# Expert FFN rewritten from dense evaluation to top-2 routing through per-expert row queues in DRAM, with run-time choice of expert and row block

A Trainium2 kernel in Tile, reviewed for correctness before it was run.

## The reference

~~~python
import numpy as np
import jax
import jax.numpy as jnp
def _softmax(x, axis=-1):
    return jax.nn.softmax(x, axis=axis)
def _gelu(x):
    return jax.nn.gelu(x, approximate=True)
def _silu(x):
    return jax.nn.silu(x)
def _sigmoid(x):
    return jax.nn.sigmoid(x)
def _layernorm(x, axis=-1, eps=1e-05):
    m = jnp.mean(x, axis=axis, keepdims=True)
    v = jnp.var(x, axis=axis, keepdims=True)
    return (x - m) / jnp.sqrt(v + eps)
def _scatter_add(tgt, idx, src, axis=0):
    return tgt.at[idx].add(src)
def _segment_sum(src, seg, n):
    return jax.ops.segment_sum(src, seg, n)
kernel_name = 'mk_gnn_ffn_d1_gnn_r16_0bcf02'
def setup_inputs(seed: int=0):
    np.random.seed(seed)
    _w = jnp.asarray
    def _rec_inputs():
        import jax
        import jax.numpy as jnp
        _gk = jax.random.key(seed)
        x = -0.0002117 + 1 * jax.random.normal(jax.random.fold_in(_gk, 1), (6250, 256), jnp.float32)
        _s = jax.random.randint(jax.random.fold_in(_gk, 2), (50000,), 0, 6250, jnp.int32)
        _d = jax.random.randint(jax.random.fold_in(_gk, 3), (50000,), 0, 6250, jnp.int32)
        _loop = jnp.arange(6250, dtype=jnp.int32)
        src = jnp.concatenate([_s, _d, _loop])
        dst = jnp.concatenate([_d, _s, _loop])
        _o = jnp.argsort(dst, stable=True)
        src = src[_o]
        dst = dst[_o]
        return (x, src, dst)
    x, src, dst = _rec_inputs()
    def _L0_gnn_setup():
        import jax, jax.numpy as jnp
        import numpy as np
        N_NODES = 6250
        N_EDGES = 100000
        IN_FEATS = 256
        OUT_FEATS = 256
        key = jax.random.key(seed)
        k1, k2, k3, k4, k5, k6 = jax.random.split(key, 6)
        h = jax.random.normal(k1, (N_NODES, IN_FEATS), dtype=jnp.float32)
        norm = jax.random.uniform(k2, (N_NODES, 1), dtype=jnp.float32)
        W = jax.random.normal(k3, (OUT_FEATS, IN_FEATS), dtype=jnp.float32) * (1.0 / np.sqrt(IN_FEATS))
        b = jax.random.normal(k4, (OUT_FEATS,), dtype=jnp.float32) * 0.01
        src = jax.random.randint(k5, (N_EDGES,), 0, N_NODES, dtype=jnp.int32)
        dst = jax.random.randint(k6, (N_EDGES,), 0, N_NODES, dtype=jnp.int32)
        return {'h': h, 'norm': norm, 'W': W, 'b': b, 'src': src, 'dst': dst}
    _L0_gnn_all = _L0_gnn_setup()
    _L0_gnn_in = {k: v for k, v in _L0_gnn_all.items() if k in ('W', 'b')}
    del _L0_gnn_all
    def _L0_ffn_setup():
        import jax, jax.numpy as jnp
        import numpy as np
        B, S, D, H, E, K = (8, 512, 256, 1024, 8, 2)
        key = jax.random.key(seed)
        ks = jax.random.split(key, 7)
        s_in = 1.0 / np.sqrt(D)
        s_hid = 1.0 / np.sqrt(H)
        return {'x': jax.random.normal(ks[0], (B, S, D), dtype=jnp.float32), 'Wg': jax.random.uniform(ks[1], (E, D), jnp.float32, -s_in, s_in), 'bg': jax.random.uniform(ks[2], (E,), jnp.float32, -s_in, s_in), 'W1': jax.random.uniform(ks[3], (E, H, D), jnp.float32, -s_in, s_in), 'b1': jax.random.uniform(ks[4], (E, H), jnp.float32, -s_in, s_in), 'W2': jax.random.uniform(ks[5], (E, D, H), jnp.float32, -s_hid, s_hid), 'b2': jax.random.uniform(ks[6], (E, D), jnp.float32, -s_hid, s_hid)}
    _L0_ffn_all = _L0_ffn_setup()
    _L0_ffn_in = {k: v for k, v in _L0_ffn_all.items() if k in ('Wg', 'bg', 'W1', 'b1', 'W2', 'b2')}
    del _L0_ffn_all
    return {'x': x, 'src': src, 'dst': dst, 'L0_gnn_W': _L0_gnn_in['W'], 'L0_gnn_b': _L0_gnn_in['b'], 'L0_ffn_Wg': _L0_ffn_in['Wg'], 'L0_ffn_bg': _L0_ffn_in['bg'], 'L0_ffn_W1': _L0_ffn_in['W1'], 'L0_ffn_b1': _L0_ffn_in['b1'], 'L0_ffn_W2': _L0_ffn_in['W2'], 'L0_ffn_b2': _L0_ffn_in['b2']}
def reference(x, src, dst, L0_gnn_W, L0_gnn_b, L0_ffn_Wg, L0_ffn_bg, L0_ffn_W1, L0_ffn_b1, L0_ffn_W2, L0_ffn_b2):
    import jax
    import jax.numpy as jnp
    def _L0_gnn_ref(h, norm, W, b, src, dst):
        import jax, jax.numpy as jnp
        import numpy as np
        N_NODES = 6250
        N_EDGES = 100000
        IN_FEATS = 256
        OUT_FEATS = 256
        x = h @ W.T + b
        x = norm * x
        msg = x[src]
        agg = jax.ops.segment_sum(msg, dst, num_segments=h.shape[0])
        return agg * norm
    def _L0_ffn_ref(x, Wg, bg, W1, b1, W2, b2):
        import jax, jax.numpy as jnp
        import numpy as np
        B, S, D, H, E, K = (8, 512, 256, 1024, 8, 2)
        gate_scores = jnp.einsum('bsd,ed->bse', x, Wg) + bg
        topk_scores, topk_idx = jax.lax.top_k(gate_scores, K)
        topk_probs = jax.nn.softmax(topk_scores, axis=-1)
        combine = jnp.sum(topk_probs[..., None] * jax.nn.one_hot(topk_idx, E, dtype=x.dtype), axis=-2)
        out = jnp.zeros_like(x)
        for e in range(E):
            h = jax.nn.relu(jnp.einsum('bsd,hd->bsh', x, W1[e]) + b1[e])
            y = jnp.einsum('bsh,dh->bsd', h, W2[e]) + b2[e]
            out = out + combine[..., e:e + 1] * y
        return out
    deg = jnp.maximum(jax.ops.segment_sum(jnp.ones(dst.shape, jnp.float32), dst, num_segments=6250), 1.0)
    deg_isqrt = deg ** (-0.5)
    x = x + _L0_gnn_ref(_layernorm(x, axis=-1), deg_isqrt[:, None], L0_gnn_W, L0_gnn_b, src, dst)
    x = x + _L0_ffn_ref(_layernorm(x, axis=-1)[None], L0_ffn_Wg, L0_ffn_bg, L0_ffn_W1, L0_ffn_b1, L0_ffn_W2, L0_ffn_b2)[0]
    return x
~~~

## The kernel before

This version passed the check below.

~~~python
from contextlib import ExitStack
import concourse.bass as bass
import concourse.tile as tile
from concourse import mybir
from concourse._compat import with_exitstack
F32 = mybir.dt.float32
BF16 = mybir.dt.bfloat16
I32 = mybir.dt.int32
U32 = mybir.dt.uint32
AF = mybir.ActivationFunctionType
OP = mybir.AluOpType
PSUM = bass.MemoryType.PSUM
DRAM = bass.MemoryType.DRAM
P = 128
N = 6250
NT = 49
NP = NT * P
LAST = N - (NT - 1) * P
D = 256
E = 106250
NC = 831
PADS = NC * P - E
NE = 8
H = 1024
HB = H // P
EPS = 1e-5
COPIES = 3
AHEAD = 12
HC = 16
@with_exitstack
def gnn_ffn(ctx: ExitStack, tc: tile.TileContext, x, srcT, dstT, gW, gb, Wg, bg, W1, b1, W2, b2, out):
    nc = tc.nc
    consts = ctx.enter_context(tc.tile_pool(name="consts", bufs=1))
    dram = ctx.enter_context(tc.tile_pool(name="dram", bufs=1, space=DRAM))
    table = dram.tile([NP, D], F32, name="table")
    sums = [dram.tile([NP + P, D], F32, name=f"sums{k}") for k in range(COPIES)]
    src = consts.tile([P, NC], I32, name="src")
    dst = consts.tile([P, NC], I32, name="dst")
    nc.sync.dma_start(dst, dstT)
    nc.sync.dma_start(src, srcT)
    jp = consts.tile([P, P], I32, name="jp")
    nc.gpsimd.iota(jp, pattern=[[1, P]], base=0, channel_multiplier=-1)
    col_i = consts.tile([P, P], I32, name="col_i")
    nc.gpsimd.iota(col_i, pattern=[[1, P]], base=0, channel_multiplier=0)
    spare_i = consts.tile([P, 1], I32, name="spare_i")
    nc.gpsimd.iota(spare_i, pattern=[[0, 1]], base=NP, channel_multiplier=1)
    ident = consts.tile([P, P], F32, name="ident")
    nc.vector.tensor_scalar(ident, jp, 0.0, None, op0=OP.is_equal)
    before = consts.tile([P, P], F32, name="before")
    nc.vector.tensor_scalar(before, jp, 0.0, None, op0=OP.is_lt)
    col_f = consts.tile([P, P], F32, name="col_f")
    nc.vector.tensor_copy(col_f, col_i)
    col_b = consts.tile([P, P], BF16, name="col_b")
    nc.vector.tensor_copy(col_b, col_i)
    spare = consts.tile([P, 1], F32, name="spare")
    nc.vector.tensor_copy(spare, spare_i)
    ones = consts.tile([1, P], F32, name="ones")
    nc.vector.memset(ones, 1.0)
    xr = consts.tile([P, NT, D], F32, name="xr")
    nc.vector.memset(xr[96:P, NT - 1, :], 0.0)
    for t in range(0, NT, 7):
        full = min(7, NT - 1 - t)
        nc.sync.dma_start(xr[:, t:t + full, :],
                          x[t * P:(t + full) * P, :].rearrange("(t p) d -> p t d", p=P))
    nc.sync.dma_start(xr[:LAST, NT - 1, :], x[(NT - 1) * P:N, :])
    gw = consts.tile([P, 2, D], F32, name="gw")
    nc.scalar.dma_start(gw, gW.rearrange("(k p) o -> p k o", p=P))
    gbs = consts.tile([1, D], F32, name="gbs")
    nc.scalar.dma_start(gbs, gb)
    wg = consts.tile([P, 2, NE], F32, name="wg")
    nc.scalar.dma_start(wg, Wg.rearrange("(k p) e -> p k e", p=P))
    bgs = consts.tile([P, NE], F32, name="bgs")
    nc.scalar.dma_start(bgs, bg.to_broadcast([P, NE]))
    b1s = consts.tile([P, NE * HB], F32, name="b1s")
    nc.scalar.dma_start(b1s, b1)
    b2s = consts.tile([NE, D], F32, name="b2s")
    nc.scalar.dma_start(b2s, b2)
    wts = ctx.enter_context(tc.tile_pool(name="wts", bufs=2))
    w1t, w2t = {}, {}
    def load_expert(e):
        w1t[e] = wts.tile([P, 2, H], F32, name="w1")
        nc.scalar.dma_start(w1t[e], W1[e].rearrange("(k p) h -> p k h", p=P))
        w2t[e] = wts.tile([P, HB, D], F32, name="w2")
        nc.scalar.dma_start(w2t[e], W2[e].rearrange("(k p) d -> p k d", p=P))
    load_expert(0)
    norm = consts.tile([P, NT], F32, name="norm")
    def rsqrt(pool, y, v, shape):
        r = pool.tile(shape, F32, name="rs")
        nc.scalar.activation(r, v, AF.Sqrt)
        nc.vector.reciprocal(y, r)
        s = pool.tile(shape, F32, name="rs2")
        nc.vector.tensor_mul(s, y, y)
        nc.vector.tensor_mul(s, s, v)
        nc.vector.tensor_scalar(s, s, -0.5, 1.5, op0=OP.mult, op1=OP.add)
        nc.vector.tensor_mul(y, y, s)
    def layernorm_stats(pool, tiles, n):
        mv = pool.tile([P, n, 2], F32, name="mv")
        for i, t in enumerate(tiles):
            st = pool.tile([P, 6], F32, name="st")
            nc.vector.bn_stats(st, xr[:, t, :])
            nc.vector.bn_aggr(mv[:, i, :], st)
        v = pool.tile([P, n], F32, name="v")
        nc.vector.tensor_scalar(v, mv[:, :, 1], EPS, None, op0=OP.add)
        rstd = pool.tile([P, n], F32, name="rstd")
        rsqrt(pool, rstd, v, [P, n])
        return mv, rstd
    def normalise(pool, t, i, mv, rstd):
        h = pool.tile([P, D], F32, name="h")
        nc.vector.tensor_scalar(h, xr[:, t, :], mv[:, i, 0:1], rstd[:, i:i + 1],
                                op0=OP.subtract, op1=OP.mult)
        return h
    with (tc.tile_pool(name="deg", bufs=2) as deg, tc.tile_pool(name="lin", bufs=2) as lin,
          tc.tile_pool(name="degp", bufs=1, space=PSUM) as degp,
          tc.tile_pool(name="linp", bufs=2, space=PSUM) as linp):
        zero = deg.tile([P, 10, D], F32, name="zero", bufs=1)
        nc.gpsimd.memset(zero, 0.0)
        for s in sums:
            for t in range(0, NT + 1, 10):
                nc.scalar.dma_start(s[t * P:(t + 10) * P, :].rearrange("(t p) d -> p t d", p=P), zero)
        part = deg.tile([P, NC], I32, name="part", bufs=1)
        hi = deg.tile([P, NC], BF16, name="hi", bufs=1)
        nc.vector.tensor_scalar(part, dst, 7, None, op0=OP.arith_shift_right)
        nc.vector.tensor_copy(hi, part)
        part2 = deg.tile([P, NC], I32, name="part2", bufs=1)
        lo = deg.tile([P, NC], BF16, name="lo", bufs=1)
        nc.vector.tensor_scalar(part2, dst, P - 1, None, op0=OP.bitwise_and)
        nc.vector.tensor_copy(lo, part2)
        count = degp.tile([P, NT], F32, name="count")
        for c0 in range(0, NC, HC):
            n = min(HC, NC - c0)
            ol = deg.tile([P, HC, P], BF16, name="ol")
            nc.vector.tensor_tensor(ol[:, :n, :], col_b[:, None, :].to_broadcast([P, n, P]),
                                    lo[:, c0:c0 + n].unsqueeze(2).to_broadcast([P, n, P]), op=OP.is_equal)
            oh = deg.tile([P, HC, NT], BF16, name="oh")
            nc.vector.tensor_tensor(oh[:, :n, :], col_b[:, None, :NT].to_broadcast([P, n, NT]),
                                    hi[:, c0:c0 + n].unsqueeze(2).to_broadcast([P, n, NT]), op=OP.is_equal)
            for i in range(n):
                nc.tensor.matmul(count, ol[:, i, :], oh[:, i, :], start=(c0 + i == 0), stop=(c0 + i == NC - 1))
        degs = deg.tile([P, NT], F32, name="degs", bufs=1)
        nc.vector.tensor_scalar(degs, count, 1.0, None, op0=OP.max)
        rsqrt(deg, norm, degs, [P, NT])
        for g in range(0, NT, 7):
            mv, rstd = layernorm_stats(lin, range(g, g + 7), 7)
            y = lin.tile([P, 7, D], F32, name="y")
            for i in range(7):
                h = normalise(lin, g + i, i, mv, rstd)
                pt = linp.tile([P, 2, P], F32, name="pt")
                for k in range(2):
                    nc.tensor.transpose(pt[:, k, :], h[:, k * P:(k + 1) * P], ident)
                hT = lin.tile([P, 2, P], F32, name="hT")
                nc.scalar.activation(hT, pt, AF.Copy)
                py = linp.tile([P, D], F32, name="py")
                nc.tensor.matmul(py, ones, gbs, start=True, stop=False)
                for k in range(2):
                    nc.tensor.matmul(py, hT[:, k, :], gw[:, k, :], start=False, stop=(k == 1))
                nc.scalar.activation(y[:, i, :], py, AF.Copy, scale=norm[:, g + i:g + i + 1])
            nc.sync.dma_start(table[g * P:(g + 7) * P, :].rearrange("(t p) d -> p t d", p=P), y)
    with (tc.tile_pool(name="edge", bufs=4) as edge,
          tc.tile_pool(name="edgep", bufs=3, space=PSUM) as edgep):
        dstf = edge.tile([P, NC], F32, name="dstf", bufs=1)
        nc.vector.tensor_copy(dstf, dst)
        rows, same, index = {}, {}, {}
        def gather(c):
            rows[c] = edge.tile([P, D], F32, name="rows", bufs=AHEAD + 4)
            nc.gpsimd.indirect_dma_start(
                out=rows[c], out_offset=None, in_=table[:, :],
                in_offset=bass.IndirectOffsetOnAxis(ap=src[:, c:c + 1], axis=0))
        def compare(c0, n):
            pd = edgep.tile([P, 4, P], F32, name="pd", bufs=2)
            for i in range(n):
                nc.tensor.transpose(pd[:, i, :], dstf[:, c0 + i:c0 + i + 1].to_broadcast([P, P]), ident)
            sm = edge.tile([P, 4, P], F32, name="sm")
            earlier = edge.tile([P, 4], F32, name="earlier")
            scr = edge.tile([P, P], F32, name="scr")
            for i in range(n):
                nc.vector.tensor_scalar(sm[:, i, :], pd[:, i, :], dstf[:, c0 + i:c0 + i + 1], None,
                                        op0=OP.is_equal)
                nc.vector.scalar_tensor_tensor(scr, sm[:, i, :], 1.0, before, op0=OP.mult, op1=OP.mult,
                                               accum_out=earlier[:, i:i + 1])
            first = edge.tile([P, 4], F32, name="first")
            nc.vector.tensor_scalar(first[:, :n], earlier[:, :n], 0.0, None, op0=OP.is_equal)
            away = edge.tile([P, 4], F32, name="away")
            nc.vector.tensor_scalar(away[:, :n], dstf[:, c0:c0 + n], spare, None, op0=OP.subtract)
            nc.vector.tensor_mul(away[:, :n], away[:, :n], first[:, :n])
            ix = edge.tile([P, 4], I32, name="ix")
            nc.vector.tensor_scalar(ix[:, :n], away[:, :n], spare, None, op0=OP.add)
            for i in range(n):
                same[c0 + i] = sm[:, i, :]
                index[c0 + i] = ix[:, i:i + 1]
        def scatter(c):
            ps = edgep.tile([P, D], F32, name="ps")
            nc.tensor.matmul(ps, same.pop(c), rows.pop(c), start=True, stop=True)
            o = edge.tile([P, D], F32, name="o", bufs=8)
            nc.scalar.activation(o, ps, AF.Copy)
            nc.gpsimd.indirect_dma_start(
                out=sums[c % COPIES][:, :],
                out_offset=bass.IndirectOffsetOnAxis(ap=index.pop(c), axis=0),
                in_=o, in_offset=None, compute_op=OP.add)
        for c in range(AHEAD):
            gather(c)
        compare(0, 4)
        for c in range(NC):
            if c % 4 == 0 and c + 4 < NC:
                compare(c + 4, min(4, NC - c - 4))
            if c + AHEAD < NC:
                gather(c + AHEAD)
            scatter(c)
    big = ctx.enter_context(tc.tile_pool(name="big", bufs=1))
    work = ctx.enter_context(tc.tile_pool(name="work", bufs=2))
    ffnp = ctx.enter_context(tc.tile_pool(name="ffnp", bufs=2, space=PSUM))
    xT = big.tile([P, 2, NP], F32, name="xT")
    comb = big.tile([P, NT, NE], F32, name="comb")
    groups = [range(g, min(g + 4, NT)) for g in range(0, NT, 4)]
    def mix(tiles):
        n, t0 = len(tiles), tiles[0]
        for u in range(0, n, 2):
            m = min(2, n - u)
            ag = [work.tile([P, 2, D], F32, name=f"ag{k}") for k in range(COPIES)]
            for k in range(COPIES):
                nc.sync.dma_start(ag[k][:, :m, :], sums[k][(t0 + u) * P:(t0 + u + m) * P, :]
                                  .rearrange("(t p) d -> p t d", p=P))
            for k in range(1, COPIES):
                nc.vector.tensor_add(ag[0][:, :m, :], ag[0][:, :m, :], ag[k][:, :m, :])
            for i in range(m):
                t = t0 + u + i
                nc.vector.scalar_tensor_tensor(xr[:, t, :], ag[0][:, i, :], norm[:, t:t + 1], xr[:, t, :],
                                               op0=OP.mult, op1=OP.add)
        mv, rstd = layernorm_stats(work, tiles, n)
        sc = work.tile([P, n, NE], F32, name="sc")
        for i, t in enumerate(tiles):
            h = normalise(work, t, i, mv, rstd)
            pt = ffnp.tile([P, 2, P], F32, name="pt")
            for k in range(2):
                nc.tensor.transpose(pt[:, k, :], h[:, k * P:(k + 1) * P], ident)
            nc.vector.tensor_copy(xT[:, :, t * P:(t + 1) * P], pt)
            pg = ffnp.tile([P, NE], F32, name="pt")
            for k in range(2):
                nc.tensor.matmul(pg, xT[:, k, t * P:(t + 1) * P], wg[:, k, :], start=(k == 0), stop=(k == 1))
            nc.vector.tensor_add(sc[:, i, :], pg, bgs)
        mx = work.tile([P, n, NE], F32, name="mx")
        ix = work.tile([P, n, NE], U32, name="ix")
        for i in range(n):
            nc.vector.max(mx[:, i, :], sc[:, i, :])
            nc.vector.max_index(ix[:, i, :], mx[:, i, :], sc[:, i, :])
        ixf = work.tile([P, n, 2], F32, name="ixf")
        nc.vector.tensor_copy(ixf, ix[:, :, 0:2])
        ex = work.tile([P, n], F32, name="ex")
        nc.vector.tensor_sub(ex, mx[:, :, 1], mx[:, :, 0])
        nc.scalar.activation(ex, ex, AF.Exp)
        pr = work.tile([P, n, 2], F32, name="pr")
        nc.vector.tensor_scalar(pr[:, :, 1], ex, 1.0, None, op0=OP.add)
        nc.vector.reciprocal(pr[:, :, 0], pr[:, :, 1])
        nc.vector.tensor_mul(pr[:, :, 1], ex, pr[:, :, 0])
        for i, t in enumerate(tiles):
            second = work.tile([P, NE], F32, name="second")
            for j, o in ((0, comb[:, t, :]), (1, second)):
                nc.vector.tensor_scalar(o, col_f[:, :NE], ixf[:, i, j:j + 1], pr[:, i, j:j + 1],
                                        op0=OP.is_equal, op1=OP.mult)
            nc.vector.tensor_add(comb[:, t, :], comb[:, t, :], second)
            pc = ffnp.tile([NE, P], F32, name="pt")
            nc.tensor.transpose(pc, comb[:, t, :], ident)
            cT = work.tile([NE, P], F32, name="cT")
            nc.vector.tensor_copy(cT, pc)
            pb = ffnp.tile([P, D], F32, name="py")
            nc.tensor.matmul(pb, cT, b2s, start=True, stop=True)
            nc.vector.tensor_add(xr[:, t, :], pb, xr[:, t, :])
    def up(e, tiles):
        n = len(tiles) * P
        c0 = tiles[0] * P
        hT = work.tile([P, HB, 512], F32, name="hid")
        for b in range(HB):
            ph = ffnp.tile([P, 512], F32, name="ph", bufs=3)
            for k in range(2):
                nc.tensor.matmul(ph[:, :n], w1t[e][:, k, b * P:(b + 1) * P], xT[:, k, c0:c0 + n],
                                 start=(k == 0), stop=(k == 1))
            nc.scalar.activation(hT[:, b, :n], ph[:, :n], AF.Relu, bias=b1s[:, e * HB + b:e * HB + b + 1])
        return hT
    def down(e, tiles, hT):
        for i, t in enumerate(tiles):
            py = ffnp.tile([P, D], F32, name="py")
            for b in range(HB):
                nc.tensor.matmul(py, hT[:, b, i * P:(i + 1) * P], w2t[e][:, b, :],
                                 start=(b == 0), stop=(b == HB - 1))
            nc.vector.scalar_tensor_tensor(xr[:, t, :], py, comb[:, t, e:e + 1], xr[:, t, :],
                                           op0=OP.mult, op1=OP.add)
        if e == NE - 1:
            t0, t1 = tiles[0], tiles[-1] + 1
            full = min(t1, NT - 1)
            if full > t0:
                nc.sync.dma_start(out[t0 * P:full * P, :].rearrange("(t p) d -> p t d", p=P), xr[:, t0:full, :])
            if t1 == NT:
                nc.sync.dma_start(out[(NT - 1) * P:N, :], xr[:LAST, NT - 1, :])
    mix(groups[0])
    pending = None
    for e in range(NE):
        if e + 1 < NE:
            load_expert(e + 1)
        for g, tiles in enumerate(groups):
            if e == 0 and g + 1 < len(groups):
                mix(groups[g + 1])
            hT = up(e, tiles)
            if pending is not None:
                down(*pending)
            pending = (e, tiles, hT)
    down(*pending)
def kernel(x, src, dst, L0_gnn_W, L0_gnn_b, L0_ffn_Wg, L0_ffn_bg, L0_ffn_W1, L0_ffn_b1, L0_ffn_W2, L0_ffn_b2):
    import numpy as np
    import concourse.bacc as bacc
    from concourse.bass_utils import run_bass_kernel_spmd
    def edges(v, pad):
        return np.ascontiguousarray(np.concatenate([np.asarray(v), pad]).reshape(NC, P).T)
    pad_src = np.zeros(PADS, np.int32)
    pad_dst = np.arange(NP + P - PADS, NP + P, dtype=np.int32)
    arrays = {
        "x": np.ascontiguousarray(x),
        "srcT": edges(src, pad_src),
        "dstT": edges(dst, pad_dst),
        "gW": np.ascontiguousarray(np.asarray(L0_gnn_W).T),
        "gb": np.ascontiguousarray(L0_gnn_b).reshape(1, D),
        "Wg": np.ascontiguousarray(np.asarray(L0_ffn_Wg).T),
        "bg": np.ascontiguousarray(L0_ffn_bg).reshape(1, NE),
        "W1": np.ascontiguousarray(np.asarray(L0_ffn_W1).transpose(0, 2, 1)),
        "b1": np.ascontiguousarray(np.asarray(L0_ffn_b1).reshape(NE * HB, P).T),
        "W2": np.ascontiguousarray(np.asarray(L0_ffn_W2).transpose(0, 2, 1)),
        "b2": np.ascontiguousarray(L0_ffn_b2),
    }
    nc = bacc.Bacc("TRN2", target_bir_lowering=False, num_devices=1)
    args = [nc.dram_tensor(f"in_{n}", a.shape, mybir.dt.from_np(a.dtype), kind="ExternalInput").ap()
            for n, a in arrays.items()]
    args.append(nc.dram_tensor("out", (N, D), F32, kind="ExternalOutput").ap())
    with tile.TileContext(nc) as tc:
        gnn_ffn(tc, *args)
    r = run_bass_kernel_spmd(nc, [{f"in_{n}": a for n, a in arrays.items()}], core_ids=[0])
    return r.results[0]["out"]
~~~

## The change

The dense FFN ran all eight experts on every node. This version writes each normalised row only into the DRAM queues of its two chosen experts, at positions obtained from a prefix-count matmul. It then runs 56 blocks of 256 rows, each on the expert with the most waiting rows, loading that expert's weights and rows through register-held offsets. At the end each node gathers its two result rows and adds them with its softmax weights, so far fewer matmuls are needed and FFN blocks overlap with routing.

~~~diff
--- before.py
+++ after.py
@@ -6,8 +6,10 @@
 F32 = mybir.dt.float32
 BF16 = mybir.dt.bfloat16
 I32 = mybir.dt.int32
 U32 = mybir.dt.uint32
+SP = mybir.EngineType.SP
+ACT = mybir.EngineType.Activation
 AF = mybir.ActivationFunctionType
 OP = mybir.AluOpType
 PSUM = bass.MemoryType.PSUM
 DRAM = bass.MemoryType.DRAM
@@ -23,17 +25,25 @@
 NE = 8
 H = 1024
 HB = H // P
 EPS = 1e-5
+FT = 256
+CAP = 27 * FT
+QR = NE * CAP
+LAG = 8
+STEPS = (2 * N + NE * (FT - 1)) // FT
+WB = 2 * H + HB
 COPIES = 3
 AHEAD = 12
 HC = 16
 @with_exitstack
-def gnn_ffn(ctx: ExitStack, tc: tile.TileContext, x, srcT, dstT, gW, gb, Wg, bg, W1, b1, W2, b2, out):
+def gnn_ffn(ctx: ExitStack, tc: tile.TileContext, x, srcT, dstT, gW, gb, Wg, bg, W1, W2, b2, out):
     nc = tc.nc
     consts = ctx.enter_context(tc.tile_pool(name="consts", bufs=1))
     dram = ctx.enter_context(tc.tile_pool(name="dram", bufs=1, space=DRAM))
     table = dram.tile([NP, D], F32, name="table")
+    hq = dram.tile([QR + P, D], F32, name="hq")
+    yq = dram.tile([QR + P, D], F32, name="yq")
     sums = [dram.tile([NP + P, D], F32, name=f"sums{k}") for k in range(COPIES)]
     src = consts.tile([P, NC], I32, name="src")
     dst = consts.tile([P, NC], I32, name="dst")
     nc.sync.dma_start(dst, dstT)
@@ -53,8 +63,12 @@
     col_b = consts.tile([P, P], BF16, name="col_b")
     nc.vector.tensor_copy(col_b, col_i)
     spare = consts.tile([P, 1], F32, name="spare")
     nc.vector.tensor_copy(spare, spare_i)
+    below = consts.tile([P, P], BF16, name="below")
+    nc.vector.tensor_scalar(below, jp, 0.0, None, op0=OP.is_gt)
+    every = consts.tile([P, P], BF16, name="every")
+    nc.vector.memset(every, 1.0)
     ones = consts.tile([1, P], F32, name="ones")
     nc.vector.memset(ones, 1.0)
     xr = consts.tile([P, NT, D], F32, name="xr")
     nc.vector.memset(xr[96:P, NT - 1, :], 0.0)
@@ -70,20 +84,10 @@
     wg = consts.tile([P, 2, NE], F32, name="wg")
     nc.scalar.dma_start(wg, Wg.rearrange("(k p) e -> p k e", p=P))
     bgs = consts.tile([P, NE], F32, name="bgs")
     nc.scalar.dma_start(bgs, bg.to_broadcast([P, NE]))
-    b1s = consts.tile([P, NE * HB], F32, name="b1s")
-    nc.scalar.dma_start(b1s, b1)
     b2s = consts.tile([NE, D], F32, name="b2s")
     nc.scalar.dma_start(b2s, b2)
-    wts = ctx.enter_context(tc.tile_pool(name="wts", bufs=2))
-    w1t, w2t = {}, {}
-    def load_expert(e):
-        w1t[e] = wts.tile([P, 2, H], F32, name="w1")
-        nc.scalar.dma_start(w1t[e], W1[e].rearrange("(k p) h -> p k h", p=P))
-        w2t[e] = wts.tile([P, HB, D], F32, name="w2")
-        nc.scalar.dma_start(w2t[e], W2[e].rearrange("(k p) d -> p k d", p=P))
-    load_expert(0)
     norm = consts.tile([P, NT], F32, name="norm")
     def rsqrt(pool, y, v, shape):
         r = pool.tile(shape, F32, name="rs")
         nc.scalar.activation(r, v, AF.Sqrt)
@@ -204,14 +208,36 @@
                 compare(c + 4, min(4, NC - c - 4))
             if c + AHEAD < NC:
                 gather(c + AHEAD)
             scatter(c)
-    big = ctx.enter_context(tc.tile_pool(name="big", bufs=1))
+    wts = ctx.enter_context(tc.tile_pool(name="wts", bufs=2))
+    keep = ctx.enter_context(tc.tile_pool(name="keep", bufs=1))
     work = ctx.enter_context(tc.tile_pool(name="work", bufs=2))
     ffnp = ctx.enter_context(tc.tile_pool(name="ffnp", bufs=2, space=PSUM))
-    xT = big.tile([P, 2, NP], F32, name="xT")
-    comb = big.tile([P, NT, NE], F32, name="comb")
-    groups = [range(g, min(g + 4, NT)) for g in range(0, NT, 4)]
+    pos = keep.tile([P, NT, 2], I32, name="pos")
+    prob = keep.tile([P, NT, 2], F32, name="prob")
+    first_row = keep.tile([P, NE], F32, name="first_row")
+    nc.vector.tensor_scalar(first_row, col_f[:, :NE], float(CAP), None, op0=OP.mult)
+    filled = keep.tile([P, NE], F32, name="filled")
+    nc.vector.tensor_copy(filled, first_row)
+    taken = keep.tile([P, NE], F32, name="taken")
+    nc.vector.tensor_copy(taken, first_row)
+    valid = keep.tile([P, 1], F32, name="valid")
+    nc.vector.tensor_scalar(valid, spare, float(NP + LAST), None, op0=OP.is_lt)
+    dump = keep.tile([P, 1], F32, name="dump")
+    nc.vector.tensor_scalar(dump, spare, float(QR - NP), None, op0=OP.add)
+    nodump = keep.tile([P, 1], F32, name="nodump")
+    nc.vector.tensor_mul(nodump, dump, valid)
+    nc.vector.tensor_sub(dump, dump, nodump)
+    blank = keep.tile([P, 2 * FT // P, D], F32, name="blank")
+    nc.gpsimd.memset(blank, 0.0)
+    nc.scalar.dma_start(yq[QR:QR + P, :], blank[:, 0, :])
+    def blank_ends():
+        ends = work.tile([1, NE], I32, name="ends", bufs=1)
+        nc.vector.tensor_copy(ends, filled[0:1, :])
+        for e in range(NE):
+            end = nc.values_load(ends[0:1, e:e + 1], engines=(ACT,), min_val=0, max_val=QR - 2 * FT)
+            nc.scalar.dma_start(hq[bass.ds(end, 2 * FT), :].rearrange("(a p) d -> p a d", p=P), blank)
     def mix(tiles):
         n, t0 = len(tiles), tiles[0]
         for u in range(0, n, 2):
             m = min(2, n - u)
@@ -226,17 +252,20 @@
                 nc.vector.scalar_tensor_tensor(xr[:, t, :], ag[0][:, i, :], norm[:, t:t + 1], xr[:, t, :],
                                                op0=OP.mult, op1=OP.add)
         mv, rstd = layernorm_stats(work, tiles, n)
         sc = work.tile([P, n, NE], F32, name="sc")
+        h2 = work.tile([P, n, D], F32, name="h2")
         for i, t in enumerate(tiles):
-            h = normalise(work, t, i, mv, rstd)
+            nc.vector.tensor_scalar(h2[:, i, :], xr[:, t, :], mv[:, i, 0:1], rstd[:, i:i + 1],
+                                    op0=OP.subtract, op1=OP.mult)
             pt = ffnp.tile([P, 2, P], F32, name="pt")
             for k in range(2):
-                nc.tensor.transpose(pt[:, k, :], h[:, k * P:(k + 1) * P], ident)
-            nc.vector.tensor_copy(xT[:, :, t * P:(t + 1) * P], pt)
+                nc.tensor.transpose(pt[:, k, :], h2[:, i, k * P:(k + 1) * P], ident)
+            hT = work.tile([P, 2, P], F32, name="hT")
+            nc.vector.tensor_copy(hT, pt)
             pg = ffnp.tile([P, NE], F32, name="pt")
             for k in range(2):
-                nc.tensor.matmul(pg, xT[:, k, t * P:(t + 1) * P], wg[:, k, :], start=(k == 0), stop=(k == 1))
+                nc.tensor.matmul(pg, hT[:, k, :], wg[:, k, :], start=(k == 0), stop=(k == 1))
             nc.vector.tensor_add(sc[:, i, :], pg, bgs)
         mx = work.tile([P, n, NE], F32, name="mx")
         ix = work.tile([P, n, NE], U32, name="ix")
         for i in range(n):
@@ -246,64 +275,148 @@
         nc.vector.tensor_copy(ixf, ix[:, :, 0:2])
         ex = work.tile([P, n], F32, name="ex")
         nc.vector.tensor_sub(ex, mx[:, :, 1], mx[:, :, 0])
         nc.scalar.activation(ex, ex, AF.Exp)
-        pr = work.tile([P, n, 2], F32, name="pr")
+        pr = prob[:, t0:t0 + n, :]
         nc.vector.tensor_scalar(pr[:, :, 1], ex, 1.0, None, op0=OP.add)
         nc.vector.reciprocal(pr[:, :, 0], pr[:, :, 1])
         nc.vector.tensor_mul(pr[:, :, 1], ex, pr[:, :, 0])
+        sel = work.tile([P, 2, n, NE], F32, name="sel")
+        for j in range(2):
+            nc.vector.tensor_tensor(sel[:, j], col_f[:, None, :NE].to_broadcast([P, n, NE]),
+                                    ixf[:, :, j:j + 1].to_broadcast([P, n, NE]), op=OP.is_equal)
+        if tiles[-1] == NT - 1:
+            nc.vector.tensor_scalar(sel[:, :, n - 1, :], sel[:, :, n - 1, :], valid, None, op0=OP.mult)
+        both = work.tile([P, n, NE], BF16, name="both")
+        nc.vector.tensor_add(both, sel[:, 0], sel[:, 1])
+        pp = ffnp.tile([P, 2, n, NE], F32, name="pt")
+        nc.tensor.matmul(pp[:, 0], below, both, start=True, stop=True)
+        nc.tensor.matmul(pp[:, 1], every, both, start=True, stop=True)
+        place = work.tile([P, n, NE], F32, name="place")
+        for i in range(n):
+            nc.vector.tensor_add(place[:, i, :], pp[:, 0, i, :], filled)
+            nc.vector.tensor_add(filled, pp[:, 1, i, :], filled)
+        posf = work.tile([P, n, 2], F32, name="posf")
+        scr = work.tile([P, NE], F32, name="scr")
+        for i in range(n):
+            for j in range(2):
+                nc.vector.scalar_tensor_tensor(scr, sel[:, j, i, :], 1.0, place[:, i, :], op0=OP.mult, op1=OP.mult,
+                                               accum_out=posf[:, i, j:j + 1])
+        if tiles[-1] == NT - 1:
+            nc.vector.tensor_scalar(posf[:, n - 1, :], posf[:, n - 1, :], dump, None, op0=OP.add)
+        nc.vector.tensor_copy(pos[:, t0:t0 + n, :], posf)
         for i, t in enumerate(tiles):
-            second = work.tile([P, NE], F32, name="second")
-            for j, o in ((0, comb[:, t, :]), (1, second)):
-                nc.vector.tensor_scalar(o, col_f[:, :NE], ixf[:, i, j:j + 1], pr[:, i, j:j + 1],
+            for j in range(2):
+                ixs = work.tile([P, 1], I32, name="ixs", bufs=4)
+                nc.vector.tensor_copy(ixs, posf[:, i, j:j + 1])
+                nc.gpsimd.indirect_dma_start(
+                    out=hq[:, :], out_offset=bass.IndirectOffsetOnAxis(ap=ixs, axis=0),
+                    in_=h2[:, i, :], in_offset=None)
+            comb = work.tile([P, 2, NE], F32, name="comb")
+            for j in range(2):
+                nc.vector.tensor_scalar(comb[:, j, :], col_f[:, :NE], ixf[:, i, j:j + 1], pr[:, i, j:j + 1],
                                         op0=OP.is_equal, op1=OP.mult)
-            nc.vector.tensor_add(comb[:, t, :], comb[:, t, :], second)
+            nc.vector.tensor_add(comb[:, 0, :], comb[:, 0, :], comb[:, 1, :])
             pc = ffnp.tile([NE, P], F32, name="pt")
-            nc.tensor.transpose(pc, comb[:, t, :], ident)
+            nc.tensor.transpose(pc, comb[:, 0, :], ident)
             cT = work.tile([NE, P], F32, name="cT")
             nc.vector.tensor_copy(cT, pc)
             pb = ffnp.tile([P, D], F32, name="py")
             nc.tensor.matmul(pb, cT, b2s, start=True, stop=True)
             nc.vector.tensor_add(xr[:, t, :], pb, xr[:, t, :])
-    def up(e, tiles):
-        n = len(tiles) * P
-        c0 = tiles[0] * P
-        hT = work.tile([P, HB, 512], F32, name="hid")
+    def choose():
+        left = work.tile([P, NE], F32, name="left")
+        nc.vector.tensor_sub(left, filled, taken)
+        lm = work.tile([P, NE], F32, name="lm")
+        nc.vector.max(lm, left)
+        li = work.tile([P, NE], U32, name="li")
+        nc.vector.max_index(li, lm, left)
+        lf = work.tile([P, 1], F32, name="lf")
+        nc.vector.tensor_copy(lf, li[:, 0:1])
+        which = work.tile([P, NE], F32, name="which")
+        nc.vector.tensor_scalar(which, col_f[:, :NE], lf, None, op0=OP.is_equal)
+        rowf = work.tile([P, 1], F32, name="rowf")
+        scr = work.tile([P, NE], F32, name="scr")
+        nc.vector.scalar_tensor_tensor(scr, which, 1.0, taken, op0=OP.mult, op1=OP.mult, accum_out=rowf)
+        nc.vector.scalar_tensor_tensor(taken, which, float(FT), taken, op0=OP.mult, op1=OP.add)
+        go = work.tile([P, 2], I32, name="go")
+        nc.vector.tensor_scalar(go[:, 0:1], lf, float(P), None, op0=OP.mult)
+        nc.vector.tensor_copy(go[:, 1:2], rowf)
+        return go
+    def fetch():
+        go = choose()
+        we = nc.values_load(go[0:1, 0:1], engines=(SP,), min_val=0, max_val=(NE - 1) * P)
+        row = nc.values_load(go[0:1, 1:2], engines=(SP,), min_val=0, max_val=QR - FT)
+        xs = work.tile([P, 2, D], F32, name="xs")
+        nc.sync.dma_start(xs, hq[bass.ds(row, FT), :].rearrange("(a p) d -> p a d", p=P))
+        w1 = wts.tile([P, WB], F32, name="w1")
+        nc.sync.dma_start(w1, W1[bass.ds(we, P), :])
+        w2 = wts.tile([P, HB * D], F32, name="w2")
+        nc.sync.dma_start(w2, W2[bass.ds(we, P), :])
+        return row, xs, w1, w2
+    def up(row, xs, w1, w2):
+        px = ffnp.tile([P, 2, FT], F32, name="px", bufs=1)
+        for a in range(2):
+            for k in range(2):
+                nc.tensor.transpose(px[:, k, a * P:(a + 1) * P], xs[:, a, k * P:(k + 1) * P], ident)
+        xT = work.tile([P, 2, FT], F32, name="xT")
+        nc.vector.tensor_copy(xT, px)
+        hid = work.tile([P, HB, FT], F32, name="hid")
         for b in range(HB):
-            ph = ffnp.tile([P, 512], F32, name="ph", bufs=3)
+            ph = ffnp.tile([P, FT], F32, name="ph", bufs=3)
             for k in range(2):
-                nc.tensor.matmul(ph[:, :n], w1t[e][:, k, b * P:(b + 1) * P], xT[:, k, c0:c0 + n],
+                nc.tensor.matmul(ph, w1[:, k * H + b * P:k * H + (b + 1) * P], xT[:, k, :],
                                  start=(k == 0), stop=(k == 1))
-            nc.scalar.activation(hT[:, b, :n], ph[:, :n], AF.Relu, bias=b1s[:, e * HB + b:e * HB + b + 1])
-        return hT
-    def down(e, tiles, hT):
-        for i, t in enumerate(tiles):
+            nc.scalar.activation(hid[:, b, :], ph, AF.Relu, bias=w1[:, 2 * H + b:2 * H + b + 1])
+        return hid
+    def down(row, xs, w1, w2, hid):
+        ys = work.tile([P, 2, D], F32, name="ys")
+        for a in range(2):
             py = ffnp.tile([P, D], F32, name="py")
             for b in range(HB):
-                nc.tensor.matmul(py, hT[:, b, i * P:(i + 1) * P], w2t[e][:, b, :],
+                nc.tensor.matmul(py, hid[:, b, a * P:(a + 1) * P], w2[:, b * D:(b + 1) * D],
                                  start=(b == 0), stop=(b == HB - 1))
-            nc.vector.scalar_tensor_tensor(xr[:, t, :], py, comb[:, t, e:e + 1], xr[:, t, :],
-                                           op0=OP.mult, op1=OP.add)
-        if e == NE - 1:
-            t0, t1 = tiles[0], tiles[-1] + 1
-            full = min(t1, NT - 1)
-            if full > t0:
-                nc.sync.dma_start(out[t0 * P:full * P, :].rearrange("(t p) d -> p t d", p=P), xr[:, t0:full, :])
-            if t1 == NT:
-                nc.sync.dma_start(out[(NT - 1) * P:N, :], xr[:LAST, NT - 1, :])
-    mix(groups[0])
+            nc.vector.tensor_copy(ys[:, a, :], py)
+        nc.sync.dma_start(yq[bass.ds(row, FT), :].rearrange("(a p) d -> p a d", p=P), ys)
+    groups = [range(g, min(g + 4, NT)) for g in range(0, NT, 4)]
+    fetched = []
     pending = None
-    for e in range(NE):
-        if e + 1 < NE:
-            load_expert(e + 1)
-        for g, tiles in enumerate(groups):
-            if e == 0 and g + 1 < len(groups):
-                mix(groups[g + 1])
-            hT = up(e, tiles)
+    done = started = 0
+    def advance(upto):
+        nonlocal pending, done, started
+        while done < upto:
+            while started < min(upto, done + 2):
+                fetched.append(fetch())
+                started += 1
+            f = fetched.pop(0)
+            hid = up(*f)
             if pending is not None:
                 down(*pending)
-            pending = (e, tiles, hT)
+            pending = (*f, hid)
+            done += 1
+    for g, tiles in enumerate(groups):
+        mix(tiles)
+        if g + 1 == len(groups):
+            blank_ends()
+        advance(min(STEPS, max(0, tiles[-1] + 1 - LAG)) if g + 1 < len(groups) else STEPS)
     down(*pending)
+    for g, tiles in enumerate(groups):
+        for t in tiles:
+            for j in range(2):
+                yb = work.tile([P, D], F32, name="yb", bufs=6)
+                ixs = work.tile([P, 1], I32, name="ixs", bufs=4)
+                nc.vector.tensor_copy(ixs, pos[:, t, j:j + 1])
+                nc.gpsimd.indirect_dma_start(
+                    out=yb, out_offset=None, in_=yq[:, :],
+                    in_offset=bass.IndirectOffsetOnAxis(ap=ixs, axis=0))
+                nc.vector.scalar_tensor_tensor(xr[:, t, :], yb, prob[:, t, j:j + 1], xr[:, t, :],
+                                               op0=OP.mult, op1=OP.add)
+        t0, t1 = tiles[0], tiles[-1] + 1
+        full = min(t1, NT - 1)
+        if full > t0:
+            nc.sync.dma_start(out[t0 * P:full * P, :].rearrange("(t p) d -> p t d", p=P), xr[:, t0:full, :])
+        if t1 == NT:
+            nc.sync.dma_start(out[(NT - 1) * P:N, :], xr[:LAST, NT - 1, :])
 def kernel(x, src, dst, L0_gnn_W, L0_gnn_b, L0_ffn_Wg, L0_ffn_bg, L0_ffn_W1, L0_ffn_b1, L0_ffn_W2, L0_ffn_b2):
     import numpy as np
     import concourse.bacc as bacc
     from concourse.bass_utils import run_bass_kernel_spmd
@@ -318,11 +431,13 @@
         "gW": np.ascontiguousarray(np.asarray(L0_gnn_W).T),
         "gb": np.ascontiguousarray(L0_gnn_b).reshape(1, D),
         "Wg": np.ascontiguousarray(np.asarray(L0_ffn_Wg).T),
         "bg": np.ascontiguousarray(L0_ffn_bg).reshape(1, NE),
-        "W1": np.ascontiguousarray(np.asarray(L0_ffn_W1).transpose(0, 2, 1)),
-        "b1": np.ascontiguousarray(np.asarray(L0_ffn_b1).reshape(NE * HB, P).T),
-        "W2": np.ascontiguousarray(np.asarray(L0_ffn_W2).transpose(0, 2, 1)),
+        "W1": np.ascontiguousarray(np.concatenate([
+            np.asarray(L0_ffn_W1).transpose(0, 2, 1).reshape(NE, 2, P, H).transpose(0, 2, 1, 3).reshape(NE * P, 2 * H),
+            np.asarray(L0_ffn_b1).reshape(NE, HB, P).transpose(0, 2, 1).reshape(NE * P, HB)], axis=1)),
+        "W2": np.ascontiguousarray(
+            np.asarray(L0_ffn_W2).transpose(0, 2, 1).reshape(NE, HB, P, D).transpose(0, 2, 1, 3).reshape(NE * P, HB * D)),
         "b2": np.ascontiguousarray(L0_ffn_b2),
     }
     nc = bacc.Bacc("TRN2", target_bir_lowering=False, num_devices=1)
     args = [nc.dram_tensor(f"in_{n}", a.shape, mybir.dt.from_np(a.dtype), kind="ExternalInput").ap()
~~~

## The check

The check is the build for the chip, then a run in the instruction-level simulator with its race detector on. The run must end, and the outputs must be finite and agree with the reference within bounds. The ways it can end:

A. it passes
B. a data race: two accesses to the same memory (SBUF, PSUM or DRAM) that nothing orders, a PSUM bank conflict among them
C. a semaphore race: a wait that different increments can meet, or an increment or clear that is not ordered with a wait and can change what the wait sees
D. deadlock or hang: instructions wait on each other for ever, whether the build finds the cycle, the simulator stops, or the run times out
E. NaN or inf turns up in an output or on the way
F. wrong values: finite, but they differ from the reference by more than the check allows
G. a read of memory that was never written or still holds another tile's data, or an access out of bounds
H. the build refuses the kernel: no space, an operand or instruction that the hardware rules do not allow, or a check of the builder such as low-precision accumulation
I. the chip stops the program with an error

## The review, before the run

**Step count and queue bounds.** There are 12500 routed rows. The sum of ceil(n_e/256) is at most (12500+8·255)//256 = 56 = `STEPS`. One expert holds at most 6250 rows; with 512 blank rows that is 6762, below `CAP` = 6912. The largest `end` is 7·6912+6250 = 54634, under `QR - 2 * FT` = 54784.

**Early blocks.** After T tiles, `advance` permits T−8 steps, and `started < min(upto, done + 2)` caps the prefetch too. At the last choice 256·9 rows wait over eight experts, so the maximum is at least 288. Every block taken before the last group is therefore full, and no unwritten `hq` row is read.

**Late blocks.** At least 49 steps do real work, so at most 7 are surplus. Each takes the largest `left`, so no expert gets a second surplus block. Reads stop by filled+511, inside the 512 rows zeroed by `blank_ends`.

**Positions.** `below` is 1 where column exceeds partition, so the matmul gives an exclusive prefix count and `every` the total. Counts are exact in bf16 products with fp32 sums. Both matmuls in `pp` open and close separately, so the second start clears only written-bits, not data. The 22 invalid rows of the last tile go to `QR + p`; `yq` is zeroed there, so their later gather is finite.

**DRAM ordering.** `hq` is written by indirect DMAs over `hq[:, :]` and by `blank`, and read through `bass.ds(row, FT)`. The whole-tensor operand overlaps any dynamic slice, so Tile orders scatter against fetch. Blank writes and fetches overlap whether a dynamic slice is taken as the whole range or as its base. The same holds for `yq` blocks against the final gather. The two dump-row writes (j = 0, 1) hit the same rows but are successive writes to one tensor.

**Slots.** `w2` has two slots, and fetch(s+2) is written in the code before down(s), which still reads w2[s]. The slot is bound at first write. down(s) needs only `hid`, `py` and w2[s], none of which waits on fetch(s+2). The DMA is delayed and there is no cycle. `xs` and `w1` are released by up(s), which is earlier in the code. `hid` alternates over two slots and is released by down(s−2).

**Space.** PSUM is `pt` 2 + `py` 2 + `px` 1 + `ph` 3 = 8 banks, exactly full; `px` is 512 fp32, one bank. SBUF is about 66 KB of constants, 33 KB of weights and roughly 60 KB of work and keep tiles, which fits the 208 KiB or so that the Trainium skill's SBUF page gives as usable.

**Layouts.** The packed `W1` row is [k·H+h], then eight bias columns; `bias=w1[:, 2 * H + b:...]` matches. `W2` is [b·D+d]. The argument order matches `arrays` after `b1` is removed. Fetch and store share one `(a p) d` mapping. `accum_out` with mult/mult is the form the edge phase already used as a sum.

**Engines and registers.** `row` and `we` are loaded for SP and used only by `nc.sync`; `end` is loaded for ACT and used only by `nc.scalar`.

**Least trusted place.** This is `values_load` in `fetch`. `choose` depends only on `filled` and `taken`, so its chain can be scheduled well ahead of the DMAs that wait for weight slots. After the last routing, 16 or more steps of two SP registers each could be live, plus `row` values held until `down`. If the register allocator cannot hold them, the build refuses the kernel. Nothing in the code bounds this. Smaller doubts are `IndirectOffsetOnAxis(ap=ixs, ...)` given a whole tile, and a gather whose source `yq[:, :]` is mostly unwritten although every indexed row is written.

**Numerics.** The floating-point tiles that this change adds stay fp32 apart from exact 0/1 masks. Gating arithmetic is unchanged, and only the order of summing the expert outputs differs.

Chances: A 65%, B 5%, C 1%, D 6%, E 3%, F 4%, G 4%, H 11%, I 1%.

Forecast: A

## The result

The version passed the check.

## An earlier try

An earlier version of this change produced NaN or inf:

~~~text
NonfiniteError: hq_61 has 1536 nan elements, 2.34375%
~~~

From that version to this one:

~~~diff
--- before.py
+++ after.py
@@ -8,6 +8,7 @@
 I32 = mybir.dt.int32
 U32 = mybir.dt.uint32
 SP = mybir.EngineType.SP
+ACT = mybir.EngineType.Activation
 AF = mybir.ActivationFunctionType
 OP = mybir.AluOpType
 PSUM = bass.MemoryType.PSUM
@@ -227,6 +228,15 @@
     nodump = keep.tile([P, 1], F32, name="nodump")
     nc.vector.tensor_mul(nodump, dump, valid)
     nc.vector.tensor_sub(dump, dump, nodump)
+    blank = keep.tile([P, 2 * FT // P, D], F32, name="blank")
+    nc.gpsimd.memset(blank, 0.0)
+    nc.scalar.dma_start(yq[QR:QR + P, :], blank[:, 0, :])
+    def blank_ends():
+        ends = work.tile([1, NE], I32, name="ends", bufs=1)
+        nc.vector.tensor_copy(ends, filled[0:1, :])
+        for e in range(NE):
+            end = nc.values_load(ends[0:1, e:e + 1], engines=(ACT,), min_val=0, max_val=QR - 2 * FT)
+            nc.scalar.dma_start(hq[bass.ds(end, 2 * FT), :].rearrange("(a p) d -> p a d", p=P), blank)
     def mix(tiles):
         n, t0 = len(tiles), tiles[0]
         for u in range(0, n, 2):
@@ -385,6 +395,8 @@
             done += 1
     for g, tiles in enumerate(groups):
         mix(tiles)
+        if g + 1 == len(groups):
+            blank_ends()
         advance(min(STEPS, max(0, tiles[-1] + 1 - LAG)) if g + 1 < len(groups) else STEPS)
     down(*pending)
     for g, tiles in enumerate(groups):
~~~

## Why

**Tail blocks: `hq` rows past the fill point.** An earlier try decides this place. It lacked `blank_ends` and stopped with `hq_61 has 1536 nan elements, 2.34375%`. 1536 is 2.34375% of 65536, which is 256 × 256, one `FT` × `D` block. 1536 elements are 6 rows of 256, so the arithmetic points to a fetch of 250 routed rows and 6 rows that nothing had written.

The version that passes writes `blank` over `hq[bass.ds(end, 2 * FT), :]` for each expert, with `end` read from `filled` after the last `mix`. The largest possible end is 7·6912 + 6250 = 54634, inside `max_val=QR - 2 * FT` = 54784. An expert with 6250 rows uses 6762 rows with its blanks, below `CAP` = 6912, so no blank reaches the next queue.

Two blocks of blanks are needed. 12500 rows take at least 49 real blocks, so at most 7 of the 56 steps are surplus. An exhausted expert has `left` between −255 and 0. A surplus block on it reads at most to `filled` + 510 and drops its `left` to −256 or less, below every expert not yet chosen that way. With 7 surplus steps and 8 experts, none is chosen twice. One `FT` of blanks could leave unwritten rows in a surplus read; not run.

**Early blocks.** `blank_ends` runs once, after the last group is mixed, so it cannot protect the steps advanced before that. They are protected by `LAG`. After T tiles, at most T − 8 choices exist, and at the last one 256·9 = 2304 rows wait over eight experts. One expert then has at least 288. `LAG = 6` would leave 1792, or only 224 guaranteed; not run.

**Dump rows.** The 22 invalid rows of the last tile have `sel` zeroed by `valid`, then get `QR + p` from `dump`. The indices within one scatter are therefore distinct, and the Trainium skill's DMA page requires that of an indirect scatter. The line `nc.scalar.dma_start(yq[QR:QR + P, :], blank[:, 0, :])` makes the later gather of those rows finite. It arrived together with `blank_ends`, and the earlier run stopped on `hq`, so no run shows this line alone.

**Positions.** `below` gives an exclusive prefix count and `every` the tile total. Masks are 0 or 1 in bf16, sums are fp32, and all positions are below 2^24, so the index is exact. The two matmuls into `pp` share a bank and both use `start=True`. The Trainium skill's PSUM page says such a start clears written-bits and not data, and neither group continues afterwards.

**Weight slots.** Within one `advance` call, fetch(s+2) comes first in code order and down(s) after it; where step s+2 opens a new `advance` call, down(s) is already written and the question does not arise. The `w2` load of fetch(s+2) waits for the slot held by w2[s], which down(s) releases. down(s) waits for `hid`, `py` and a `ys` slot. That slot is freed by the store in down(s−2), which precedes fetch(s+2) in the code and goes to the same sync queue. Nothing in down(s) needs fetch(s+2), so there is no cycle.

**Space.** `pt` 2, `py` 2, `px` 1 and `ph` 3 fill the eight PSUM banks. One more buffer of any of them would not fit.

**Not settled.** The clean race check shows that no two overlapping accesses to `hq` or `yq` in this run were left unordered, but not how the dependency tracker treats run-time DRAM slices. The build also accepted the SP registers of all 56 steps without showing how close they came to a limit. How many surplus steps really ran is not shown.

## On a chip

The layer norm before the gate uses a `Sqrt` activation, and the Trainium skill's ScalarE page measures table error there (up to 58 ULP). The Newton step in `rsqrt` reduces that error. This rests on that page and the code; no chip run is shown.

## The review in hindsight

The review was right, and the counting under "Early blocks" and "Late blocks" decided it. It established that every block before the last group is full and that tail reads stay inside the blanked rows; the numbers in the earlier try's message point to such a tail read. Its bound of filled+511 is one row loose and harmless.

Two steps were thinner than they read. "down(s) needs only `hid`, `py` and w2[s]" leaves out `ys`. `nc.vector.tensor_copy(ys[:, a, :], py)` needs a `ys` slot, freed by a store on the same sync queue as the fetches. The answer holds because the store of down(s−2) does not need fetch(s+2) either.

"Blank writes and fetches overlap whether a dynamic slice is taken as the whole range or as its base" was asserted about the tracker with no line behind it; the race detector found no unordered overlap in this run, which does not show how the tracker treats such slices. The register worry in `fetch` was named as open and the build accepted it.

## What to carry to other kernels

When dense work is replaced by fixed-size blocks over variable-length queues, count what the last partial block and every surplus step read past the fill point, and write that many rows inside the queue's own space before they are read; the earlier try here failed on 1536 NaN elements, the size of 6 rows in one 256-row block. If consumption starts before filling ends, work out from the pigeonhole count that each early block is full, because a clean-up at the end cannot help it. Give masked-out rows distinct dump indices, and write the dump area of any tensor from which they are later gathered.
